# Transformer decoder with several attention stages and quantized feed-forward blocks

A Trainium2 kernel in raw Bass, and a series of changes to it. Each change is traced through the code, then its result is given.

The kernel runs a 32-tile activation through the stages of `ORDER`, keeping the tiles in SBUF in `x_res`. Each stage loops 16 times over two streams, and each stream has its own buffers `S[s]` and its own four PSUM banks `banks[s]`. The sync and scalar queues load inputs and weights, the tensor engine multiplies and transposes, and the vector, scalar and GpSimd engines do norms, copies, activations and row scales. Engines are ordered by named signals with one semaphore per stream; `Signal.value` turns the per-iteration numbers in `COUNTS` into the threshold of each wait on such a signal. Within the vector engine and within GpSimd, `OwnSteps` counts the engine's own finished instructions on one more semaphore.

## The inputs

The reference program's inputs, by name, type and shape:

~~~text
x: float32 [32, 128, 256]
ctx_1024: float32 [32, 128, 256]
mask_BxSxS2_bk1: bool [32, 128, 128]
mask_SxS2_bk0: bool [128, 128]
L0_attn_Wq: float32 [256, 256]
L0_attn_bq: float32 [256]
L0_attn_Wk: float32 [256, 256]
L0_attn_bk: float32 [256]
L0_attn_Wv: float32 [256, 256]
L0_attn_bv: float32 [256]
L0_attn_Wo: float32 [256, 256]
L0_attn_bo: float32 [256]
L0_ffn_w_gate: float32 [704, 256]
L0_ffn_w_up: float32 [704, 256]
L0_ffn_w_down: float32 [256, 704]
L1_attn_ln1_g: float32 [256]
L1_attn_ln1_b: float32 [256]
L1_attn_ln2_g: float32 [256]
L1_attn_ln2_b: float32 [256]
L1_attn_Wqkv: float32 [256, 768]
L1_attn_Wo: float32 [256, 256]
L1_attn_W1: float32 [256, 1024]
L1_attn_b1: float32 [1024]
L1_attn_W2: float32 [1024, 256]
L1_attn_b2: float32 [256]
L1_xattn_wq: float32 [256, 256]
L1_xattn_bq: float32 [256]
L1_xattn_wk: float32 [256, 256]
L1_xattn_bk: float32 [256]
L1_xattn_wv: float32 [256, 256]
L1_xattn_bv: float32 [256]
L1_xattn_wo: float32 [256, 256]
L1_xattn_bo: float32 [256]
L1_ffn_w_gate: float32 [768, 256]
L1_ffn_w_up: float32 [768, 256]
L1_ffn_w_down: float32 [256, 768]
~~~

## The kernel

This version passes the check below. Parts that the changes do not touch are left out, as marked.

~~~python
from contextlib import ExitStack
import numpy as np
import concourse.bass as bass
from concourse import mybir
F32 = mybir.dt.float32
F16 = mybir.dt.float16
BF16 = mybir.dt.bfloat16
U32 = mybir.dt.uint32
U8 = mybir.dt.uint8
ALU = mybir.AluOpType
ACT = mybir.ActivationFunctionType
AX = mybir.AxisListType
P = 128
D = 256
KD = D // P
HEADS = 16
DH = D // HEADS
SLOT = 32
PER = P // SLOT
QUADS = HEADS // PER
NB = 32
STREAMS = 2
ITER = NB // STREAMS
# ... lines 24 to 26 left out
FG = 1024
FGC = FG // P
F8 = 768
F8C = F8 // P
EPS = 1e-5
Q_SCALE = DH ** -0.5
MASK_ADD = -10000.0
MASK_OUT = -float(2 ** 100)
ROUND = 1.5 * 2 ** 23
ROUND4 = 1.5 * 2 ** 22
TIES_DOWN = 1.0 - 2.0 ** -24
QMAX16 = 32767.0
TINY = 1e-12
ATTENTION = dict(stats=1, scale=1, xn=1, xT_ps=1, xT=1, qk_ps=1, qT=1, kT=1, kbd=1, v=1, s_ps=4, shift=4,
                 prob=4, pT_ps=4, pT=4, o_ps=1, oT=1, otok_ps=1, o=1, onT_ps=1, onT=1, out_ps=1, x_new=1)
COUNTS = {
    "self": dict(ATTENTION, xbias=1),
    "cross": dict(ATTENTION, maskf=1, kbd=0, kT=0, xT_ps=0, xT=0, onT_ps=0, onT=0, out_ps=0),
    "ffn4": dict(stats=1, scale=1, xn=1, xT_ps=1, xT=1, gu_ps=1, act=1, h=1, hT_ps=1, hT=1, out_ps=1, x_new=1),
    "rope": dict(ATTENTION, stats=2, scale=2, kT=0, qkrot=1, qkT_ps=1),
    "gelu": dict(stats=1, scale=1, xn=1, xT_ps=1, xT=1, hT_ps=2, hT=1, out_ps=1, xbias=1, x_new=1),
    "cross2": dict(ATTENTION, xbias=1),
    "q_in": dict(stats=1, scale=1),
    "q_up": dict(xn=1, xT_ps=1, xT=1, gu_ps=1, act=1, mx=1),
    "q_gate": dict(h=1, act=1, mx=1),
    "q_mul": dict(xload=1, gu_ps=1, act=1, mx=1),
    "q_down": dict(h=1, hT_ps=1, hT=1, out_ps=1, x_new=1),
}
ORDER = ["self", "cross", "ffn4", "rope", "gelu", "cross2", "q_in", "q_up", "q_gate", "q_mul", "q_down"]
class Signal:
    def __init__(self, name, sems, stages):
        self.name, self.sems, self.stages = name, sems, stages
    def value(self, stage, i, n):
        before = sum(ITER * COUNTS[s].get(self.name, 0) for s in self.stages[:self.stages.index(stage)])
        return i * COUNTS[stage].get(self.name, 0) + (before + n)
    def total(self, stage):
        return self.value(stage, ITER, 0)
class OwnSteps:
    def __init__(self, engine, sem):
        self.engine, self.sem, self.base, self.n = engine, sem, 0, 0
    def step(self, instruction):
        instruction.then_inc(self.sem, 1)
        self.n += 1
        return self.base + self.n
    def wait(self, value):
        self.engine.wait_ge(self.sem, value)
    def loop(self, i, each):
        self.start, self.each = self.base + self.n, each
        self.base, self.n = i * each + self.start, 0
    def end(self):
        assert self.n == self.each, (self.n, self.each)
        self.base, self.n = self.start + ITER * self.each, 0
def decoder(nc, w, out, stages=ORDER):
    ctx = ExitStack()
    with ctx:
        def sb(name, shape, dt=F32):
            return ctx.enter_context(nc.sbuf_tensor(name, shape, dt))
        def sem(name):
            return ctx.enter_context(nc.semaphore(name))
# ... lines 86 to 99 left out
        minus_half = sb("minus_half", [P, 1])
        amax = sb("amax", [P, 2, NB])
        gmax = sb("gmax", [P, 2])
        gall = sb("gall", [P, 2])
        qs = sb("qs", [P, 5, 2])
        round_col = sb("round_col", [P, 1])
        settled = sb("settled", [P, 1])
        eps_col, quarter = sb("eps_col", [P, 1]), sb("quarter", [P, 1])
        at = [0]
        def cut(n):
            v = arena[:, at[0]:at[0] + n]
            at[0] += n
            return v
        S = [dict() for _ in range(STREAMS)]
# ... lines 114 to 147 left out
        def attention_weights(r):
            return (r[:, 0:1024].rearrange("p (k n) -> p k n", k=KD), r[:, 1024:2048].rearrange("p (k n) -> p k n", k=KD),
                    r[:, 2048:2560].rearrange("p (k n) -> p k n", k=KD), r[:, 2560:3072].rearrange("p (k n) -> p k n", k=KD))
# ... lines 151 to 154 left out
        banks = [ctx.enter_context(nc.psum_tensor(f"banks{s}", [P, 4, 512], F32)) for s in range(STREAMS)]
# ... lines 156 to 170 left out
        def wait(eng, stage, name, s, i, n):
            eng.wait_ge(sg[name].sems[s], sg[name].value(stage, i, n))
        def raised(name, s, instruction):
            instruction.then_inc(sg[name].sems[s], 1)
        has = lambda st: st in stages
        kinds = [k for k in ("self", "cross", "ffn4", "rope", "gelu", "cross2") if has(k)]
        both = range(STREAMS)
        WQ = [("g4", F4, True), ("u4", F4, True), ("d4", D, True), ("g8", F8, False), ("u8", F8, False), ("d8", D, False)]
        params = []
        for n in ("bv0", "bo0", "g1", "b1n", "g2", "b2n", "b2", "bv3", "bo3"):
            params.append((rows[n][:, :], w[n].partition_broadcast(P)))
        for n in ("bq0", "bk0", "bq3", "bk3"):
            params.append((cols[n][:, :], w[n]))
        params.append((b1_col[:, :], w["b1"]))
        params.append((mask2_u8[:, :].bitcast(U32), w["mask2"]))
        n_params = len(params)
        weight_transposes, weight_copies, copies_before = [], [], []
        places = {"g4": (w4, 0), "u4": (w4, F4), "g8": (w8, 0), "u8": (w8, F8), "d4": (w4d, 0), "d8": (w8d, 0)}
        bank = lambda k: banks[k // 4][:, k % 4, :]
        for name, nrow, _ in WQ:
            width = w[name].shape[1]
# ... lines 192 to 216 left out
        def _(sp):
            for n, (name, nrow, _) in enumerate(WQ):
                if n:
                    sp.wait_ge(raw_used, n)
                src = w[name]
                width = src.shape[1]
                full = nrow // P
                view = raw[:, 0:(nrow + P - 1) // P * width].rearrange("p (m k) -> p m k", k=width)
                sp.dma_start(view[:, 0:full, :], src[0:full * P, :].rearrange("(m p) k -> p m k", p=P)).then_inc(raw_in, 16)
                if nrow % P:
                    sp.dma_start(view[0:nrow - full * P, full, :], src[full * P:nrow, :]).then_inc(raw_in, 16)
                if n == 0:
                    sp.dma_start(x_res[:, :, :], w["x"].rearrange("b p d -> p b d")).then_inc(x_in, 16)
            if has("cross"):
                with sp.Fori(0, ITER) as i:
                    for s in both:
                        t = i * 2 + s
                        wait(sp, "cross", "s_ps", s, i, 0)
                        sp.wait_ge(consts, 5)
                        for j in range(PER):
                            sp.dma_start(S[s]["kbd"][SLOT * j:SLOT * j + DH, :, j, :],
                                         w["ctxT"].rearrange("(c j d) t -> d c j t", j=PER, d=DH)[:, :, j, bass.ds(t * P, P)])\
                              .then_inc(kv_in[s], 16)
                        sp.dma_start(S[s]["ctx"], w["ctx"][bass.ds(t, 1), :, :].rearrange("b p d -> p (b d)")).then_inc(kv_in[s], 16)
                        sp.dma_start(S[s]["mask_u8"][:, :].bitcast(U32), w["mask1"][bass.ds(t, 1), :, :].rearrange("b p d -> p (b d)"))\
                          .then_inc(kv_in[s], 16)
            if has("gelu"):
                if has("self"):
                    for s in both:
                        sp.wait_ge(sg["x_new"].sems[s], sg["x_new"].total("self"))
                sp.wait_ge(wa_in, 16 * 4)
                sp.dma_start(w_g1, w["W1"].rearrange("(k p) n -> p k n", p=P)).then_inc(wa_in, 16)
                sp.dma_start(w_g2, w["W2"].rearrange("(k p) n -> p k n", p=P)).then_inc(wa_in, 16)
            if has("cross2"):
                if has("rope"):
                    for s in both:
                        sp.wait_ge(sg["x_new"].sems[s], sg["x_new"].total("rope"))
                for dst, n in zip(att_w["cross2"], ("wq3", "wk3", "wv3", "wo3")):
                    sp.dma_start(dst, w[n].rearrange("(k p) n -> p k n", p=P)).then_inc(wb_in, 16)
                if has("gelu"):
                    for s in both:
                        sp.wait_ge(sg["x_new"].sems[s], sg["x_new"].total("gelu"))
                with sp.Fori(0, ITER) as i:
                    for s in both:
                        t = i * 2 + s
                        wait(sp, "cross2", "qk_ps", s, i, 0)
                        sp.dma_start(S[s]["ctxT"],
                                     w["ctxT"].rearrange("(k p) t -> p k t", p=P)[:, :, bass.ds(t * P, P)])\
                          .then_inc(kv_in[s], 16)
            if has("q_down"):
                with sp.Fori(0, ITER) as i:
                    for s in both:
                        wait(sp, "q_down", "x_new", s, i, 1)
                        sp.dma_start(out[bass.ds(i * 2 + s, 1), :, :].rearrange("b p d -> p (b d)"),
                                     x_res[:, bass.ds(i * 2 + s, 1), :].rearrange("p b d -> p (b d)")).then_inc(stored, 16)
                sp.wait_ge(stored, 16 * NB)
            else:
                for s in both:
                    sp.wait_ge(sg["x_new"].sems[s], sg["x_new"].total(stages[-1]))
                sp.dma_start(out.rearrange("b p d -> p b d"), x_res[:, :, :]).then_inc(stored, 16)
                sp.wait_ge(stored, 16)
        @block.gpsimd
        def _(pool):
            own = OwnSteps(pool, pool_steps)
            g = nc.gpsimd
            t = own.step(g.memset(ident[:, :], 0.0))
            t = own.step(g.memset(ident_h[:, :], 0.0))
            t = own.step(g.memset(ident_b[:, :], 0.0))
            t = own.step(g.memset(causal[:, :], 0.0))
            g.memset(round_col[:, :], ROUND)
            g.memset(minus_half[:, :], -0.5)
            g.memset(eps_col[:, :], EPS)
            g.memset(quarter[:, :], Q_SCALE)
            own.wait(t)
            for m in (ident, ident_h, ident_b):
                own.step(g.affine_select(out=m[:, :], in_=m[:, :], compare_op=ALU.not_equal, fill=1.0, base=0,
                                         pattern=[[-1, P]], channel_multiplier=1))
            t = own.step(g.affine_select(out=causal[:, :], in_=causal[:, :], compare_op=ALU.is_ge, fill=MASK_OUT, base=0,
                                         pattern=[[-1, P]], channel_multiplier=1))
            own.wait(t)
            g.memset(S[0]["ve"][:, :], 1.0).then_inc(consts, 1)
            pool.wait_ge(raw_used, len(WQ))
            for s in both:
                g.memset(S[s]["kbd"], 0.0)
                g.memset(S[s]["qkpad"], 0.0)
                g.memset(S[s]["vaug"], 0.0).then_inc(consts, 1)
                pool.wait_ge(consts, 2 + 2 * s)
                g.memset(S[s]["vaug"][:, :, DH:DH + 1], 1.0).then_inc(consts, 1)
            def row_scale(stage, s, i, n):
                wait(pool, stage, "stats", s, i, n)
                t = own.step(g.tensor_tensor(S[s]["ve"][:, :], S[s]["mv"][:, 1:2], eps_col[:, :], ALU.add))
                own.wait(t)
                if stage == "cross":
                    t = own.step(g.tensor_tensor(S[s]["ve"][:, :], S[s]["ve"][:, :], minus_half[:, :], ALU.pow))
                    own.wait(t)
                    raised("scale", s, g.tensor_tensor(S[s]["rstd"][:, :], S[s]["ve"][:, :], quarter[:, :], ALU.mult))
                else:
                    raised("scale", s, g.tensor_tensor(S[s]["rstd"][:, :], S[s]["ve"][:, :], minus_half[:, :], ALU.pow))
            pool.wait_ge(params_in, 16 * n_params)
            for st in stages:
                if st in ("self", "rope", "cross2"):
                    with pool.Fori(0, ITER) as i:
# ... lines 319 to 322 left out
                        if st != "rope":
                            for s in both:
                                wait(pool, st, "xn", s, i, 1)
                                xt = x_res[:, bass.ds(i * 2 + s, 1), :].rearrange("p b d -> p (b d)")
                                raised("xbias", s, g.tensor_tensor(xt, xt, rows["bo0" if st == "self" else "bo3"][:, :], ALU.add))
                        own.end()
                elif st == "cross":
                    with pool.Fori(0, ITER) as i:
                        own.loop(i, 4)
                        for s in both:
                            row_scale(st, s, i, 1)
                        own.end()
                elif st == "ffn4":
                    with pool.Fori(0, ITER) as i:
                        own.loop(i, 2)
                        for s in both:
                            row_scale(st, s, i, 1)
                        own.end()
                elif st == "gelu":
                    with pool.Fori(0, ITER) as i:
# ... lines 343 to 345 left out
                        for s in both:
                            wait(pool, st, "xn", s, i, 1)
                            xt, yt = (r[:, bass.ds(i * 2 + s, 1), :].rearrange("p b d -> p (b d)") for r in (x_res, y_res))
                            t = own.step(g.tensor_tensor(yt, yt, rows["b2"][:, :], ALU.add))
# ... lines 350 to 352 left out
                elif st == "q_in":
                    with pool.Fori(0, ITER) as i:
# ... lines 355 to 357 left out
                        own.end()
                    pool.wait_ge(g_row, 1)
                    g.partition_all_reduce(gall[:, 0:1], gmax[:, 0:1], P, bass.bass_isa.ReduceOp.max).then_inc(g_all, 1)
                elif st == "q_up":
                    pool.wait_ge(g_row, 2)
                    g.partition_all_reduce(gall[:, 0:2], gmax[:, 0:2], P, bass.bass_isa.ReduceOp.max).then_inc(g_all, 1)
                elif st == "q_gate":
                    pool.wait_ge(g_row, 3)
                    g.partition_all_reduce(gall[:, 0:1], gmax[:, 0:1], P, bass.bass_isa.ReduceOp.max).then_inc(g_all, 1)
                elif st == "q_mul":
                    pool.wait_ge(g_row, 4)
                    g.partition_all_reduce(gall[:, 0:1], gmax[:, 0:1], P, bass.bass_isa.ReduceOp.max).then_inc(g_all, 1)
        @block.scalar
        def _(act):
            for dst, src in params:
                act.dma_start(dst, src).then_inc(params_in, 16)
            def copy(dst, src):
                return nc.scalar.activation(dst, src, ACT.Copy)
            for dst, n in zip(att_w["self"], ("wq0", "wk0", "wv0", "wo0")):
                act.dma_start(dst, w[n].rearrange("(k p) n -> p k n", p=P)).then_inc(wa_in, 16)
            if has("rope"):
                for dst, n in zip((att_w["rope"][0], att_w["rope"][2], att_w["rope"][3]), ("wqk2", "wv2", "wo2")):
# ... lines 380 to 382 left out
            for st in stages:
                if st in ("self", "cross", "rope", "cross2"):
                    with act.Fori(0, ITER) as i:
                        if st != "cross":
                            for s in both:
                                wait(act, st, "xT_ps", s, i, 1)
                                raised("xT", s, copy(S[s]["xT"].rearrange("p c t -> p (c t)"), banks[s][:, 0, 0:D]))
                        if st == "rope":
# ... lines 391 to 393 left out
                        if st in ("cross", "rope"):
                            for s in both:
                                wait(act, st, "qk_ps" if st == "cross" else "qkT_ps", s, i, 1)
                                raised("qT", s, copy(S[s]["qT"].rearrange("p c t -> p (c t)"), banks[s][:, 1, :]))
                        if st != "cross":
# ... lines 399 to 433 left out
                elif st == "gelu":
                    with act.Fori(0, ITER) as i:
                        for s in both:
                            wait(act, st, "xT_ps", s, i, 1)
                            raised("xT", s, copy(S[s]["xT"].rearrange("p c t -> p (c t)"), banks[s][:, 0, 0:D]))
                        for s in both:
# ... lines 440 to 445 left out
                elif st == "q_up":
                    with act.Fori(0, ITER) as i:
                        for s in both:
                            wait(act, st, "xT_ps", s, i, 1)
                            copy(y_res[:, bass.ds(i * 2 + s, 1), :].rearrange("p b d -> p (b d)"), banks[s][:, 0, 0:D])
                            raised("xT", s, copy(S[s]["q8xT"].rearrange("p c t -> p (c t)"), banks[s][:, 0, 0:D]))
                        for s in both:
                            wait(act, st, "gu_ps", s, i, 1)
                            gt = gate[:, bass.ds(i * 2 + s, 1), :].rearrange("p b f -> p (b f)")
                            raised("act", s, copy(gt, banks[s][:, 1:3, :].rearrange("p b f -> p (b f)")[:, 0:F8]))
                elif st == "q_gate":
                    with act.Fori(0, ITER) as i:
                        for s in both:
                            wait(act, st, "h", s, i, 1)
                            raised("act", s, nc.scalar.activation(S[s]["q8b"], S[s]["q8a"], ACT.Sigmoid))
                elif st == "q_mul":
                    act.wait_ge(g_scale, 3)
                    with act.Fori(0, ITER) as i:
                        for s in both:
                            wait(act, st, "gu_ps", s, i, 0)
                            raised("xload", s, copy(S[s]["q8xT"].rearrange("p c t -> p (c t)"),
                                                    y_res[:, bass.ds(i * 2 + s, 1), :].rearrange("p b d -> p (b d)")))
                        for s in both:
                            wait(act, st, "gu_ps", s, i, 1)
                            wait(act, st, "mx", s, i, 0)
                            raised("act", s, nc.scalar.activation(S[s]["q8a"], banks[s][:, 1:3, :].rearrange("p b f -> p (b f)")[:, 0:F8],
                                                                  ACT.Identity, bias=round_col[:, :], scale=qs[:, 2, 1:2]))
                elif st == "q_down":
                    with act.Fori(0, ITER) as i:
# ... lines 475 to 478 left out
        def _(dve):
            own = OwnSteps(dve, dve_steps)
            v = nc.vector
            def global_scales(number, which):
                own.wait(own.base + own.n)
                n = len(which)
                v.tensor_reduce(gmax[:, 0:n], amax[:, 0:n, :], AX.X, ALU.max).then_inc(g_row, 1)
                dve.wait_ge(g_all, number)
                for k, q in enumerate(which):
                    t = own.step(v.tensor_scalar(qs[:, q, 0:1], gall[:, k:k + 1], 1.0 / QMAX16, TINY, ALU.mult, ALU.max))
                    own.wait(t)
                    v.reciprocal(qs[:, q, 1:2], qs[:, q, 0:1]).then_inc(g_scale, 1)
                dve.wait_ge(g_scale, {1: 1, 2: 3, 3: 4, 4: 5}[number])
            def block_scales(src, nblk, size, amax_t, scale_t, inv_t, levels, ties):
                t = own.step(v.tensor_reduce(amax_t, src.rearrange("p (b e) -> p b e", e=size), AX.X, ALU.max,
                                             apply_absolute_value=True))
                own.wait(t)
                t = own.step(v.tensor_scalar(scale_t, amax_t, 1.0 / levels, TINY, ALU.mult, ALU.max))
                own.wait(t)
                t = own.step(v.reciprocal(inv_t, scale_t))
                own.wait(t)
                t = own.step(v.tensor_scalar(inv_t, inv_t, ties, None, ALU.mult))
                own.wait(t)
# ... lines 502 to 516 left out
            for n, (name, nrow, is4) in enumerate(WQ):
# ... lines 518 to 532 left out
                else:
# ... lines 534 to 540 left out
                    own.wait(t)
                    v.tensor_tensor(view(src), view(y), spread(sc), ALU.mult).then_inc(raw_q, 1)
                for k, (dst, src_ps) in enumerate(weight_copies[n]):
                    dve.wait_ge(raw_t, copies_before[n] + k + 1)
# ... lines 545 to 547 left out
                    else:
                        own.step(last)
            dve.wait_ge(params_in, 16 * n_params)
            for n in ("bq0", "bq3"):
                own.step(v.tensor_scalar(cols[n][:, :], cols[n][:, :], Q_SCALE, None, ALU.mult))
# ... lines 553 to 555 left out
            dve.wait_ge(x_in, 16)
            dve.wait_ge(consts, 5)
            def tile(r, i, s):
                return r[:, bass.ds(i * 2 + s, 1), :].rearrange("p b d -> p (b d)")
            def norm(st, i, n, src, dst, name):
                ts = [own.step(v.bn_stats(S[s]["bn"][:, :], src(s))) for s in both]
                own.wait(ts[1])
                v.tensor_copy(settled[:, :], S[1]["bn"][:, 0:1])
                for s in both:
                    raised("stats", s, v.bn_aggr(S[s]["mv"][:, :], S[s]["bn"][:, :]))
                ts = []
                for s in both:
                    wait(dve, st, "scale", s, i, n)
                    wait(dve, st, "stats", s, i, n)
                    ins = v.tensor_scalar(dst(s), src(s) if dst(s).ndim == 2 else src(s).rearrange("p (h e) -> p h e", h=HEADS),
                                          S[s]["mv"][:, 0:1], S[s]["rstd"][:, 0:1], ALU.subtract, ALU.mult)
                    if name:
                        raised(name, s, ins)
                    else:
                        ts.append(own.step(ins))
                return ts
            for st in stages:
                if st in ("self", "cross", "rope", "cross2"):
                    if st == "rope":
                        dve.wait_ge(wb_in, 16 * 5)
                    with dve.Fori(0, ITER) as i:
                        own.loop(i, {"self": 12, "cross": 12, "rope": 26, "cross2": 12}[st])
                        xs = lambda s: tile(x_res, i, s)
                        ys = lambda s: tile(y_res, i, s)
                        if st == "cross":
                            norm(st, i, 1, xs, lambda s: S[s]["qkpad"][:, 0:HEADS, 0:DH], "xn")
                            for s in both:
                                dve.wait_ge(kv_in[s], (i + 1) * (16 * (PER + 2)))
                                raised("maskf", s, v.tensor_scalar(S[s]["maskf"][:, :], S[s]["mask_u8"][:, :], MASK_ADD, None, ALU.mult))
                                raised("v", s, v.tensor_copy(S[s]["vaug"][:, :, 0:DH], S[s]["ctx"].rearrange("p (h e) -> p h e", h=HEADS)))
                        elif st == "rope":
                            ts = norm(st, i, 1, xs, ys, None)
                            own.wait(ts[1])
                            v.tensor_copy(settled[:, :], S[1]["mv"][:, 0:1])
                            ts = norm(st, i, 2, ys, lambda s: S[s]["xn"], None)
                            for s in both:
                                own.wait(ts[s])
                                ts[s] = own.step(v.tensor_tensor(S[s]["xn"], S[s]["xn"], rows["g1"][:, :], ALU.mult))
                            for s in both:
                                own.wait(ts[s])
# ... lines 601 to 662 left out
                        own.end()
                elif st == "ffn4":
                    with dve.Fori(0, ITER) as i:
                        own.loop(i, 2 + 2 * (10 + 10))
                        xs = lambda s: tile(x_res, i, s)
                        ts = [own.step(v.bn_stats(S[s]["bn"][:, :], xs(s))) for s in both]
                        own.wait(ts[1])
                        v.tensor_copy(settled[:, :], S[1]["bn"][:, 0:1])
                        for s in both:
                            raised("stats", s, v.bn_aggr(S[s]["mv"][:, :], S[s]["bn"][:, :]))
                        for s in both:
                            b = S[s]
                            wait(dve, st, "scale", s, i, 1)
                            wait(dve, st, "stats", s, i, 1)
                            t = own.step(v.tensor_scalar(b["xn"], xs(s), b["mv"][:, 0:1], b["rstd"][:, 0:1], ALU.subtract, ALU.mult))
                            own.wait(t)
# ... lines 679 to 682 left out
                        for s in both:
                            b = S[s]
                            wait(dve, st, "gu_ps", s, i, 1)
                            wait(dve, st, "act", s, i, 1)
                            halves = b["hid"].rearrange("p (b f) -> p b f", b=2)
# ... lines 688 to 769 left out
                elif st == "q_mul":
# ... lines 771 to 789 left out
                    for s in both:
                        wait(dve, st, "mx", s, ITER - 1, 1)
                    global_scales(4, (4,))
                elif st == "q_down":
# ... lines 794 to 808 left out
        def _(pe):
# ... lines 810 to 816 left out
                    last.then_inc(raw_t, 1)
                if n + 1 < len(WQ):
                    pe.wait_ge(raw_used, n + 1)
            pe.wait_ge(raw_used, len(WQ))
            pe.wait_ge(consts, 5)
            pe.wait_ge(mask2_ready, 1)
            pe.wait_ge(wa_in, 16 * 4)
            for st in stages:
                if st in ("self", "cross", "rope", "cross2"):
                    mask_w, idm = {"self": (None, None), "cross": (None, ident_h), "rope": (causal, ident_b),
                                   "cross2": (mask2, ident_b)}[st]
                    if st == "rope":
                        pe.wait_ge(wb_in, 16 * 5)
                    if st == "cross2":
                        pe.wait_ge(wb_in, 16 * ((5 if has("rope") else 0) + 4))
                    with pe.Fori(0, ITER) as i:
                        for s in both:
                            b, ps = S[s], banks[s]
                            wait(pe, st, "xn", s, i, 1)
                            if st == "cross":
                                for c in range(QUADS):
# ... lines 838 to 844 left out
                        if st != "cross":
                            wq, wk, wv, _ = att_w[st]
                            for s in both:
                                b, ps = S[s], banks[s]
                                wait(pe, st, "xT", s, i, 1)
                                src = b["xT"]
                                if st == "cross2":
                                    pe.wait_ge(kv_in[s], (i + 1) * 16 + (16 * (PER + 2) * ITER if has("cross") else 0))
                                    src = b["ctxT"]
                                if st == "rope":
# ... lines 855 to 875 left out
                        def scores(s, c):
                            b, ps = S[s], banks[s]
                            masked = st != "self"
                            last = mm(ps[:, 2 + c % 2, :], b["qT"][:, c, :], b["kbd"][:, c].rearrange("p j t -> p (j t)"),
                                      start=True, stop=not masked)
                            if masked:
                                m = b["maskf"] if st == "cross" else mask_w
                                last = mm(ps[:, 2 + c % 2, :], idm[:, :], m[:, :].unsqueeze(1).to_broadcast([P, PER, P]),
                                          start=False, stop=True)
                            raised("s_ps", s, last)
                        def weighted(s, c):
                            b, ps = S[s], banks[s]
                            for j in range(PER):
                                last = mm(ps[SLOT * j:SLOT * (j + 1), 0, c * P:(c + 1) * P], b["vaug"][:, c * PER + j, :],
                                          b["pT"][:, c % 2, j, :], start=True, stop=True)
                            return last
# ... lines 892 to 967 left out
                elif st == "gelu":
                    pe.wait_ge(wa_in, 16 * 6)
                    with pe.Fori(0, ITER) as i:
                        for s in both:
                            b, ps = S[s], banks[s]
                            wait(pe, st, "xn", s, i, 1)
                            for k in range(KD):
                                last = tr(ps[:, 0, k * P:(k + 1) * P], b["xn"][:, k * P:(k + 1) * P], ident[:, :])
                            raised("xT_ps", s, last)
                        for s in both:
                            b, ps = S[s], banks[s]
                            wait(pe, st, "xT", s, i, 1)
                            for c in range(FGC):
                                for k in range(KD):
# ... lines 982 to 991 left out
                elif st == "q_up":
                    with pe.Fori(0, ITER) as i:
                        for s in both:
                            b, ps = S[s], banks[s]
                            wait(pe, st, "xn", s, i, 1)
                            for k in range(KD):
                                last = tr(ps[:, 0, k * P:(k + 1) * P], b["q8x"][:, k * P:(k + 1) * P], ident[:, :])
                            raised("xT_ps", s, last)
                        for s in both:
                            b, ps = S[s], banks[s]
                            wait(pe, st, "xT", s, i, 1)
                            for a in range(3):
                                for k in range(KD):
                                    last = mm(ps[:, 1 + a, :], b["q8xT"][:, k, :], w8[:, k, a * 512:(a + 1) * 512],
                                              start=k == 0, stop=k == KD - 1)
                            raised("gu_ps", s, last)
                elif st == "q_mul":
                    with pe.Fori(0, ITER) as i:
                        for s in both:
                            b, ps = S[s], banks[s]
                            wait(pe, st, "xload", s, i, 1)
                            wait(pe, st, "act", s, i, 0)
                            for a, n in ((0, 512), (1, 256)):
# ... lines 1015 to 1032 left out
def kernel(**inputs):
    import concourse.bacc as bacc
    from concourse.bass_utils import run_bass_kernel_spmd
    a = {k: np.asarray(v) for k, v in inputs.items()}
    def heads_apart(m):
        m = m.reshape(m.shape[:-1] + (HEADS, DH))
        out = np.zeros(m.shape[:-1] + (SLOT,), m.dtype)
        out[..., :DH] = m
        return out.reshape(m.shape[:-2] + (HEADS * SLOT,))
    freq = (10000.0 ** -(np.arange(0, DH, 2, dtype=np.float32) / np.float32(DH))).astype(np.float32)
    theta = np.arange(P, dtype=np.float32)[:, None] * freq[None, :]
    scales = np.repeat(np.array([Q_SCALE, 1.0], np.float32), HEADS)[None, :, None]
    cos, sin = (np.broadcast_to(f(theta)[:, None, :], (P, 2 * HEADS, DH // 2)) * scales for f in (np.cos, np.sin))
    data = {
        "x": a["x"], "ctx": a["ctx_1024"], "ctxT": a["ctx_1024"].transpose(2, 0, 1).reshape(D, NB * P),
        "mask1": a["mask_BxSxS2_bk1"].view(np.uint32), "mask2": a["mask_SxS2_bk0"].view(np.uint32),
        "wq0": heads_apart(a["L0_attn_Wq"].T), "wk0": heads_apart(a["L0_attn_Wk"].T), "wv0": a["L0_attn_Wv"].T,
        "wo0": a["L0_attn_Wo"].T, "bq0": heads_apart(a["L0_attn_bq"]).reshape(QUADS, P).T, "bk0": heads_apart(a["L0_attn_bk"]).reshape(QUADS, P).T,
        "bv0": a["L0_attn_bv"], "bo0": a["L0_attn_bo"],
        "g4": a["L0_ffn_w_gate"], "u4": a["L0_ffn_w_up"], "d4": a["L0_ffn_w_down"],
        "g1": a["L1_attn_ln1_g"], "b1n": a["L1_attn_ln1_b"], "g2": a["L1_attn_ln2_g"], "b2n": a["L1_attn_ln2_b"],
        "wqk2": a["L1_attn_Wqkv"][:, :2 * D], "wv2": a["L1_attn_Wqkv"][:, 2 * D:], "wo2": a["L1_attn_Wo"],
        "W1": a["L1_attn_W1"], "b1": a["L1_attn_b1"].reshape(FGC, P).T, "W2": a["L1_attn_W2"], "b2": a["L1_attn_b2"],
        "wq3": heads_apart(a["L1_xattn_wq"].T), "wk3": heads_apart(a["L1_xattn_wk"].T), "wv3": a["L1_xattn_wv"].T,
        "wo3": a["L1_xattn_wo"].T, "bq3": heads_apart(a["L1_xattn_bq"]).reshape(QUADS, P).T, "bk3": heads_apart(a["L1_xattn_bk"]).reshape(QUADS, P).T,
        "bv3": a["L1_xattn_bv"], "bo3": a["L1_xattn_bo"],
        "g8": a["L1_ffn_w_gate"], "u8": a["L1_ffn_w_up"], "d8": a["L1_ffn_w_down"],
        "cos": np.repeat(cos.reshape(P, D), 2, axis=1), "sin": sin.reshape(P, D),
    }
    data = {k: np.ascontiguousarray(v) for k, v in data.items()}
    nc = bacc.Bacc("TRN2", target_bir_lowering=False, num_devices=1)
    w = {k: nc.dram_tensor(f"in_{k}", v.shape, mybir.dt.from_np(v.dtype), kind="ExternalInput").ap() for k, v in data.items()}
    out = nc.dram_tensor("out", (NB, P, D), F32, kind="ExternalOutput").ap()
# ... lines 1066 to 1069 left out
~~~

## The check

Each version is built for the chip and then run in the instruction-level simulator with its race detector on. The run must end, and the outputs must be finite and agree with the reference within bounds. A version can fail by a data race (a PSUM bank conflict among them), a semaphore race, a deadlock, NaN or inf, wrong values, a read of memory that it has not written, or a refusal by the build. The simulator fills memory that was never written with NaN and refuses most reads of bytes that still belong to an earlier tile.

## Change 1, to the kernel above

~~~diff
--- before.py
+++ after.py
@@ -365,6 +365,13 @@
                     pool.wait_ge(g_row, 3)
                     g.partition_all_reduce(gall[:, 0:1], gmax[:, 0:1], P, bass.bass_isa.ReduceOp.max).then_inc(g_all, 1)
                 elif st == "q_mul":
+                    for s in both:
+                        pool.wait_ge(sg["xT"].sems[s], sg["xT"].total("q_up"))
+                    with pool.Fori(0, ITER) as i:
+                        for s in both:
+                            wait(pool, st, "gu_ps", s, i, 0)
+                            raised("xload", s, g.tensor_copy(S[s]["q8xT"].rearrange("p c t -> p (c t)"),
+                                                             y_res[:, bass.ds(i * 2 + s, 1), :].rearrange("p b d -> p (b d)")))
                     pool.wait_ge(g_row, 4)
                     g.partition_all_reduce(gall[:, 0:1], gmax[:, 0:1], P, bass.bass_isa.ReduceOp.max).then_inc(g_all, 1)
         @block.scalar
@@ -461,10 +468,6 @@
                 elif st == "q_mul":
                     act.wait_ge(g_scale, 3)
                     with act.Fori(0, ITER) as i:
-                        for s in both:
-                            wait(act, st, "gu_ps", s, i, 0)
-                            raised("xload", s, copy(S[s]["q8xT"].rearrange("p c t -> p (c t)"),
-                                                    y_res[:, bass.ds(i * 2 + s, 1), :].rearrange("p b d -> p (b d)")))
                         for s in both:
                             wait(act, st, "gu_ps", s, i, 1)
                             wait(act, st, "mx", s, i, 0)
~~~

The change moves the `q_mul` reload of `q8xT` from `y_res` off the scalar engine and onto GpSimd, which first waits for the `q_up` total of `xT`. Two things are to be checked: whether that `xT` total also covers the scalar engine's earlier writes of `y_res`, and whether the `gu_ps` wait keeps each reload behind the matmuls that still read `q8xT`.

In `q_up` the scalar engine issues, per stream and iteration, the copy into `y_res` and then the copy into `q8xT` that carries `raised("xT", ...)`. `COUNTS` gives `xT` one raise in `self`, `ffn4`, `rope`, `gelu`, `cross2` and `q_up`, so `total("q_up")` is 6 * 16 = 96, the raise of the last `q_up` iteration. The Trainium skill's page "PSUM — Partial Sum Buffer" states that ScalarE's queue is strict FIFO, that matmuls complete in program order and that engine-attached increments fire on completion. At 96 on both semaphores all 32 `y_res` tiles are written.

`gu_ps` counts in `ffn4`, `q_up` and `q_mul`, so `wait(pool, st, "gu_ps", s, i, 0)` asks for 32 + i. Count 32 sits on the last of six `q_up` matmuls; each further count closes one `q_mul` iteration. PE waits for `xload` to reach i + 1, so reload i falls after the old reads and before the new ones.

Both buffers are in SBUF, which GpSimd can reach. All its reloads are issued before `pool.wait_ge(g_row, 4)`, so no wait circles.

Verdict: it passes the check.

Result: the version passed the check.

## Change 2, to the kernel above

~~~diff
--- before.py
+++ after.py
@@ -182,7 +182,7 @@
         for n in ("bq0", "bk0", "bq3", "bk3"):
             params.append((cols[n][:, :], w[n]))
         params.append((b1_col[:, :], w["b1"]))
-        params.append((mask2_u8[:, :].bitcast(U32), w["mask2"]))
+        params.append((mask2_u8[:, :], w["mask2"]))
         n_params = len(params)
         weight_transposes, weight_copies, copies_before = [], [], []
         places = {"g4": (w4, 0), "u4": (w4, F4), "g8": (w8, 0), "u8": (w8, F8), "d4": (w4d, 0), "d8": (w8d, 0)}
@@ -238,7 +238,7 @@
                                          w["ctxT"].rearrange("(c j d) t -> d c j t", j=PER, d=DH)[:, :, j, bass.ds(t * P, P)])\
                               .then_inc(kv_in[s], 16)
                         sp.dma_start(S[s]["ctx"], w["ctx"][bass.ds(t, 1), :, :].rearrange("b p d -> p (b d)")).then_inc(kv_in[s], 16)
-                        sp.dma_start(S[s]["mask_u8"][:, :].bitcast(U32), w["mask1"][bass.ds(t, 1), :, :].rearrange("b p d -> p (b d)"))\
+                        sp.dma_start(S[s]["mask_u8"][:, :], w["mask1"][bass.ds(t, 1), :, :].rearrange("b p d -> p (b d)"))\
                           .then_inc(kv_in[s], 16)
             if has("gelu"):
                 if has("self"):
@@ -591,7 +591,6 @@
                         elif st == "rope":
                             ts = norm(st, i, 1, xs, ys, None)
                             own.wait(ts[1])
-                            v.tensor_copy(settled[:, :], S[1]["mv"][:, 0:1])
                             ts = norm(st, i, 2, ys, lambda s: S[s]["xn"], None)
                             for s in both:
                                 own.wait(ts[s])
@@ -1045,7 +1044,7 @@
     cos, sin = (np.broadcast_to(f(theta)[:, None, :], (P, 2 * HEADS, DH // 2)) * scales for f in (np.cos, np.sin))
     data = {
         "x": a["x"], "ctx": a["ctx_1024"], "ctxT": a["ctx_1024"].transpose(2, 0, 1).reshape(D, NB * P),
-        "mask1": a["mask_BxSxS2_bk1"].view(np.uint32), "mask2": a["mask_SxS2_bk0"].view(np.uint32),
+        "mask1": a["mask_BxSxS2_bk1"].view(np.uint8), "mask2": a["mask_SxS2_bk0"].view(np.uint8),
         "wq0": heads_apart(a["L0_attn_Wq"].T), "wk0": heads_apart(a["L0_attn_Wk"].T), "wv0": a["L0_attn_Wv"].T,
         "wo0": a["L0_attn_Wo"].T, "bq0": heads_apart(a["L0_attn_bq"]).reshape(QUADS, P).T, "bk0": heads_apart(a["L0_attn_bk"]).reshape(QUADS, P).T,
         "bv0": a["L0_attn_bv"], "bo0": a["L0_attn_bo"],
~~~

The change passes both masks from the host and through their DMAs as bytes instead of `U32` words, and removes the `settled` copy between the two norms of `rope`. Two things are to be checked: whether the `mask_u8` and `mask2_u8` DMAs agree with their sources in shape and dtype, and whether `own.wait(ts[1])` alone orders the first norm's accesses of `y_res` and `mv` before the second's.

On the tile side `.bitcast(U32)` turned 128 bytes per row into 32 words; on the host `.view(np.uint32)` did the same to the sources. The diff removes both for `mask1` and for `mask2`, and `mybir.dt.from_np(v.dtype)` now declares the inputs as uint8. Each DMA therefore moves 128 rows of 128 bytes between equal shapes and equal dtypes, and asks no cast of the sync or scalar queue. The number of DMAs stays: PER + 2 = 6 per iteration, 96 on `kv_in`, and 15 in `params`.

The first norm of `rope` ends in two `tensor_scalar` instructions, both steps of `own`, which read `mv` and write `y_res`. Each step adds 1, so `own.wait(ts[1])` passes only when both have completed. The Trainium skill's page "VectorE: DVE Perf Modes" says that a same-engine read after write needs such a semaphore. The second norm's `bn_stats` reads `y_res` and its `bn_aggr` overwrites `mv` behind that wait.

The removed copy was no step, so the count of 26 in `own.loop` still holds.

Verdict: it passes the check.

Result: the version passed the check.

## Change 3, on top of change 2

This one passes the check and is taken as given; some later changes start from it.

~~~diff
--- before.py
+++ after.py
@@ -68,8 +68,10 @@
         instruction.then_inc(self.sem, 1)
         self.n += 1
         return self.base + self.n
-    def wait(self, value):
+    def wait(self, value, apart=None):
         self.engine.wait_ge(self.sem, value)
+        if apart is not None:
+            self.engine.wait_ge(apart, 1)
     def loop(self, i, each):
         self.start, self.each = self.base + self.n, each
         self.base, self.n = i * each + self.start, 0
@@ -103,8 +105,6 @@
         gall = sb("gall", [P, 2])
         qs = sb("qs", [P, 5, 2])
         round_col = sb("round_col", [P, 1])
-        settled = sb("settled", [P, 1])
-        eps_col, quarter = sb("eps_col", [P, 1]), sb("quarter", [P, 1])
         at = [0]
         def cut(n):
             v = arena[:, at[0]:at[0] + n]
@@ -244,7 +244,6 @@
                 if has("self"):
                     for s in both:
                         sp.wait_ge(sg["x_new"].sems[s], sg["x_new"].total("self"))
-                sp.wait_ge(wa_in, 16 * 4)
                 sp.dma_start(w_g1, w["W1"].rearrange("(k p) n -> p k n", p=P)).then_inc(wa_in, 16)
                 sp.dma_start(w_g2, w["W2"].rearrange("(k p) n -> p k n", p=P)).then_inc(wa_in, 16)
             if has("cross2"):
@@ -285,8 +284,6 @@
             t = own.step(g.memset(causal[:, :], 0.0))
             g.memset(round_col[:, :], ROUND)
             g.memset(minus_half[:, :], -0.5)
-            g.memset(eps_col[:, :], EPS)
-            g.memset(quarter[:, :], Q_SCALE)
             own.wait(t)
             for m in (ident, ident_h, ident_b):
                 own.step(g.affine_select(out=m[:, :], in_=m[:, :], compare_op=ALU.not_equal, fill=1.0, base=0,
@@ -304,12 +301,12 @@
                 g.memset(S[s]["vaug"][:, :, DH:DH + 1], 1.0).then_inc(consts, 1)
             def row_scale(stage, s, i, n):
                 wait(pool, stage, "stats", s, i, n)
-                t = own.step(g.tensor_tensor(S[s]["ve"][:, :], S[s]["mv"][:, 1:2], eps_col[:, :], ALU.add))
+                t = own.step(g.tensor_scalar(S[s]["ve"][:, :], S[s]["mv"][:, 1:2], EPS, None, ALU.add))
                 own.wait(t)
                 if stage == "cross":
                     t = own.step(g.tensor_tensor(S[s]["ve"][:, :], S[s]["ve"][:, :], minus_half[:, :], ALU.pow))
                     own.wait(t)
-                    raised("scale", s, g.tensor_tensor(S[s]["rstd"][:, :], S[s]["ve"][:, :], quarter[:, :], ALU.mult))
+                    raised("scale", s, g.tensor_scalar(S[s]["rstd"][:, :], S[s]["ve"][:, :], Q_SCALE, None, ALU.mult))
                 else:
                     raised("scale", s, g.tensor_tensor(S[s]["rstd"][:, :], S[s]["ve"][:, :], minus_half[:, :], ALU.pow))
             pool.wait_ge(params_in, 16 * n_params)
@@ -331,6 +328,11 @@
                         own.loop(i, 4)
                         for s in both:
                             row_scale(st, s, i, 1)
+                        for s in both:
+                            pool.wait_ge(kv_in[s], (i + 1) * (16 * (PER + 2)))
+                            raised("maskf", s, g.tensor_scalar(S[s]["maskf"][:, :], S[s]["mask_u8"][:, :], MASK_ADD, None, ALU.mult))
+                            wait(pool, st, "o_ps", s, i, 0)
+                            raised("v", s, g.tensor_copy(S[s]["vaug"][:, :, 0:DH], S[s]["ctx"].rearrange("p (h e) -> p h e", h=HEADS)))
                         own.end()
                 elif st == "ffn4":
                     with pool.Fori(0, ITER) as i:
@@ -559,9 +561,8 @@
                 return r[:, bass.ds(i * 2 + s, 1), :].rearrange("p b d -> p (b d)")
             def norm(st, i, n, src, dst, name):
                 ts = [own.step(v.bn_stats(S[s]["bn"][:, :], src(s))) for s in both]
-                own.wait(ts[1])
-                v.tensor_copy(settled[:, :], S[1]["bn"][:, 0:1])
                 for s in both:
+                    own.wait(ts[s], params_in)
                     raised("stats", s, v.bn_aggr(S[s]["mv"][:, :], S[s]["bn"][:, :]))
                 ts = []
                 for s in both:
@@ -584,10 +585,6 @@
                         ys = lambda s: tile(y_res, i, s)
                         if st == "cross":
                             norm(st, i, 1, xs, lambda s: S[s]["qkpad"][:, 0:HEADS, 0:DH], "xn")
-                            for s in both:
-                                dve.wait_ge(kv_in[s], (i + 1) * (16 * (PER + 2)))
-                                raised("maskf", s, v.tensor_scalar(S[s]["maskf"][:, :], S[s]["mask_u8"][:, :], MASK_ADD, None, ALU.mult))
-                                raised("v", s, v.tensor_copy(S[s]["vaug"][:, :, 0:DH], S[s]["ctx"].rearrange("p (h e) -> p h e", h=HEADS)))
                         elif st == "rope":
                             ts = norm(st, i, 1, xs, ys, None)
                             own.wait(ts[1])
@@ -665,9 +662,8 @@
                         own.loop(i, 2 + 2 * (10 + 10))
                         xs = lambda s: tile(x_res, i, s)
                         ts = [own.step(v.bn_stats(S[s]["bn"][:, :], xs(s))) for s in both]
-                        own.wait(ts[1])
-                        v.tensor_copy(settled[:, :], S[1]["bn"][:, 0:1])
-                        for s in both:
+                        for s in both:
+                            own.wait(ts[s], params_in)
                             raised("stats", s, v.bn_aggr(S[s]["mv"][:, :], S[s]["bn"][:, :]))
                         for s in both:
                             b = S[s]
@@ -819,7 +815,8 @@
             pe.wait_ge(raw_used, len(WQ))
             pe.wait_ge(consts, 5)
             pe.wait_ge(mask2_ready, 1)
-            pe.wait_ge(wa_in, 16 * 4)
+            if has("self"):
+                pe.wait_ge(wa_in, 16 * 4)
             for st in stages:
                 if st in ("self", "cross", "rope", "cross2"):
                     mask_w, idm = {"self": (None, None), "cross": (None, ident_h), "rope": (causal, ident_b),
~~~

## Change 4, on top of change 3

~~~diff
--- before.py
+++ after.py
@@ -367,6 +367,13 @@
                     pool.wait_ge(g_row, 3)
                     g.partition_all_reduce(gall[:, 0:1], gmax[:, 0:1], P, bass.bass_isa.ReduceOp.max).then_inc(g_all, 1)
                 elif st == "q_mul":
+                    for s in both:
+                        pool.wait_ge(sg["xT"].sems[s], sg["xT"].total("q_up"))
+                    with pool.Fori(0, ITER) as i:
+                        for s in both:
+                            wait(pool, st, "gu_ps", s, i, 0)
+                            raised("xload", s, g.tensor_copy(S[s]["q8xT"].rearrange("p c t -> p (c t)"),
+                                                             y_res[:, bass.ds(i * 2 + s, 1), :].rearrange("p b d -> p (b d)")))
                     pool.wait_ge(g_row, 4)
                     g.partition_all_reduce(gall[:, 0:1], gmax[:, 0:1], P, bass.bass_isa.ReduceOp.max).then_inc(g_all, 1)
         @block.scalar
@@ -463,10 +470,6 @@
                 elif st == "q_mul":
                     act.wait_ge(g_scale, 3)
                     with act.Fori(0, ITER) as i:
-                        for s in both:
-                            wait(act, st, "gu_ps", s, i, 0)
-                            raised("xload", s, copy(S[s]["q8xT"].rearrange("p c t -> p (c t)"),
-                                                    y_res[:, bass.ds(i * 2 + s, 1), :].rearrange("p b d -> p (b d)")))
                         for s in both:
                             wait(act, st, "gu_ps", s, i, 1)
                             wait(act, st, "mx", s, i, 0)
~~~

The change hands the `q_mul` copy from `y_res` into `q8xT` to GpSimd, behind a wait for the `q_up` total of `xT`, and drops it from the scalar engine. Two things are to be checked: whether the `gu_ps` count awaited means that the matmuls reading the old `q8xT` have finished, and whether the `xT` total means that every `y_res` tile has been written.

`gu_ps` is counted once per iteration in `ffn4`, `q_up` and `q_mul`. The value for `q_mul` is therefore 16 + 16 + i, and GpSimd's first reload waits for 32. In `q_up` the raise is attached to the last of 3 * 2 matmuls that read `q8xT`, and the Trainium skill's page "TensorE: Matmul & The Clock Gate" states that matmuls complete in program order. At 32 all `q_up` reads of that stream are over; at 32 + i, those of `q_mul` iteration i - 1 are too. In the other direction, `wait(pe, st, "xload", s, i, 1)` keeps iteration i's matmuls behind reload i.

The scalar engine writes a `y_res` tile and, next in its strict FIFO queue, the `q8xT` copy that raises `xT` on completion. Six stages up to `q_up` count one `xT` each, so the awaited total is 96 per stream. It is reached by the sixteenth such copy, with 16 tiles of `y_res` behind it.

Reload 0 waits for counts that `q_up` completes, and reload i needs matmuls fed by reload i - 1. The chain advances, and `pool.wait_ge(g_row, 4)` stands after the whole loop.

Verdict: it passes the check.

Result: the version passed the check.

## Change 5, to the kernel above

~~~diff
--- before.py
+++ after.py
@@ -285,8 +285,6 @@
             t = own.step(g.memset(causal[:, :], 0.0))
             g.memset(round_col[:, :], ROUND)
             g.memset(minus_half[:, :], -0.5)
-            g.memset(eps_col[:, :], EPS)
-            g.memset(quarter[:, :], Q_SCALE)
             own.wait(t)
             for m in (ident, ident_h, ident_b):
                 own.step(g.affine_select(out=m[:, :], in_=m[:, :], compare_op=ALU.not_equal, fill=1.0, base=0,
@@ -304,7 +302,7 @@
                 g.memset(S[s]["vaug"][:, :, DH:DH + 1], 1.0).then_inc(consts, 1)
             def row_scale(stage, s, i, n):
                 wait(pool, stage, "stats", s, i, n)
-                t = own.step(g.tensor_tensor(S[s]["ve"][:, :], S[s]["mv"][:, 1:2], eps_col[:, :], ALU.add))
+                t = own.step(g.tensor_scalar(S[s]["ve"][:, :], S[s]["mv"][:, 1:2], EPS, None, ALU.add))
                 own.wait(t)
                 if stage == "cross":
                     t = own.step(g.tensor_tensor(S[s]["ve"][:, :], S[s]["ve"][:, :], minus_half[:, :], ALU.pow))
~~~

The change drops the memsets of `eps_col` and `quarter` and makes the first add in `row_scale` a `tensor_scalar` with `EPS` as an immediate. Two things are to be checked: whether the new add yields the same `ve` and still counts as one step of `own`, and whether every buffer that `row_scale` reads in `cross`, `quarter` included, has been written by then.

The new instruction adds `EPS` to `mv[:, 1:2]` and writes `ve`, the same sum that `eps_col` gave, since that column held `EPS` in all 128 partitions. It is still wrapped in `own.step`. In `cross` two streams with an add and a `pow` make 4 steps, as `own.loop(i, 4)` declares; in `ffn4` two adds make 2. The removed memsets were not steps, so no count moves.

`row_scale` now reads `mv`, `ve` and `minus_half`, whose memset stays. In `cross` it also runs `raised("scale", s, g.tensor_tensor(S[s]["rstd"][:, :], S[s]["ve"][:, :], quarter[:, :], ALU.mult))`, a line the diff leaves alone. The only write of `quarter` was `g.memset(quarter[:, :], Q_SCALE)`, which the diff deletes; the buffer is still allocated by `sb`.

`self` comes first in `ORDER` and takes the `else` branch, which does not touch `quarter`. The first `row_scale` of `cross`, stream 0 of iteration 0, multiplies by memory that was never written. A chip would scale the queries by whatever bytes lie there.

Verdict: it reads memory that it has not written, or goes out of bounds.

Result: the version read memory that it had not written, or went out of bounds.

~~~text
RuntimeError: Attempt to read data for sbuf tensor quarter (id: 39) accessed memory that's uninitialized
~~~

## Change 6, on top of change 3

~~~diff
--- before.py
+++ after.py
@@ -367,6 +367,13 @@
                     pool.wait_ge(g_row, 3)
                     g.partition_all_reduce(gall[:, 0:1], gmax[:, 0:1], P, bass.bass_isa.ReduceOp.max).then_inc(g_all, 1)
                 elif st == "q_mul":
+                    for s in both:
+                        pool.wait_ge(sg["xT"].sems[s], sg["xT"].total("q_up"))
+                    with pool.Fori(0, ITER) as i:
+                        for s in both:
+                            wait(pool, st, "gu_ps", s, i, 0)
+                            raised("xload", s, g.tensor_copy(S[s]["q8xT"].rearrange("p c t -> p (c t)"),
+                                                             y_res[:, bass.ds(i * 2 + s, 1), :].rearrange("p b d -> p (b d)")))
                     pool.wait_ge(g_row, 4)
                     g.partition_all_reduce(gall[:, 0:1], gmax[:, 0:1], P, bass.bass_isa.ReduceOp.max).then_inc(g_all, 1)
         @block.scalar
@@ -463,10 +470,6 @@
                 elif st == "q_mul":
                     act.wait_ge(g_scale, 3)
                     with act.Fori(0, ITER) as i:
-                        for s in both:
-                            wait(act, st, "gu_ps", s, i, 0)
-                            raised("xload", s, copy(S[s]["q8xT"].rearrange("p c t -> p (c t)"),
-                                                    y_res[:, bass.ds(i * 2 + s, 1), :].rearrange("p b d -> p (b d)")))
                         for s in both:
                             wait(act, st, "gu_ps", s, i, 1)
                             wait(act, st, "mx", s, i, 0)
@@ -996,6 +999,7 @@
                         for s in both:
                             b, ps = S[s], banks[s]
                             wait(pe, st, "xT", s, i, 1)
+                            wait(pe, st, "mx", s, i, 0)
                             for a in range(3):
                                 for k in range(KD):
                                     last = mm(ps[:, 1 + a, :], b["q8xT"][:, k, :], w8[:, k, a * 512:(a + 1) * 512],
@@ -1043,14 +1047,14 @@
         "x": a["x"], "ctx": a["ctx_1024"], "ctxT": a["ctx_1024"].transpose(2, 0, 1).reshape(D, NB * P),
         "mask1": a["mask_BxSxS2_bk1"].view(np.uint8), "mask2": a["mask_SxS2_bk0"].view(np.uint8),
         "wq0": heads_apart(a["L0_attn_Wq"].T), "wk0": heads_apart(a["L0_attn_Wk"].T), "wv0": a["L0_attn_Wv"].T,
-        "wo0": a["L0_attn_Wo"].T, "bq0": heads_apart(a["L0_attn_bq"]).reshape(QUADS, P).T, "bk0": heads_apart(a["L0_attn_bk"]).reshape(QUADS, P).T,
+        "wo0": a["L0_attn_Wo"].T, "bq0": heads_apart(a["L0_attn_bq"]), "bk0": heads_apart(a["L0_attn_bk"]),
         "bv0": a["L0_attn_bv"], "bo0": a["L0_attn_bo"],
         "g4": a["L0_ffn_w_gate"], "u4": a["L0_ffn_w_up"], "d4": a["L0_ffn_w_down"],
         "g1": a["L1_attn_ln1_g"], "b1n": a["L1_attn_ln1_b"], "g2": a["L1_attn_ln2_g"], "b2n": a["L1_attn_ln2_b"],
         "wqk2": a["L1_attn_Wqkv"][:, :2 * D], "wv2": a["L1_attn_Wqkv"][:, 2 * D:], "wo2": a["L1_attn_Wo"],
-        "W1": a["L1_attn_W1"], "b1": a["L1_attn_b1"].reshape(FGC, P).T, "W2": a["L1_attn_W2"], "b2": a["L1_attn_b2"],
+        "W1": a["L1_attn_W1"], "b1": a["L1_attn_b1"], "W2": a["L1_attn_W2"], "b2": a["L1_attn_b2"],
         "wq3": heads_apart(a["L1_xattn_wq"].T), "wk3": heads_apart(a["L1_xattn_wk"].T), "wv3": a["L1_xattn_wv"].T,
-        "wo3": a["L1_xattn_wo"].T, "bq3": heads_apart(a["L1_xattn_bq"]).reshape(QUADS, P).T, "bk3": heads_apart(a["L1_xattn_bk"]).reshape(QUADS, P).T,
+        "wo3": a["L1_xattn_wo"].T, "bq3": heads_apart(a["L1_xattn_bq"]), "bk3": heads_apart(a["L1_xattn_bk"]),
         "bv3": a["L1_xattn_bv"], "bo3": a["L1_xattn_bo"],
         "g8": a["L1_ffn_w_gate"], "u8": a["L1_ffn_w_up"], "d8": a["L1_ffn_w_down"],
         "cos": np.repeat(cos.reshape(P, D), 2, axis=1), "sin": sin.reshape(P, D),
~~~

The change moves the `q_mul` reload of `q8xT` to GpSimd, adds an `mx` wait before the `q_up` matmuls, and passes `bq0`, `bk0`, `b1`, `bq3` and `bk3` without the host's reshape and transpose. Two things are to be checked: whether the awaited `mx` count is reachable before that iteration's matmuls, and whether these inputs match the shape and element order that the `cols` and `b1_col` DMAs need.

`mx` is counted only from `q_up` on, so `wait(pe, st, "mx", s, i, 0)` asks for i. It is 0 in the first iteration and afterwards needs only raises of earlier iterations, whose matmuls PE has already issued. The wait adds order and changes no data.

`heads_apart` gives `bq0` as a flat vector of 16 * 32 = 512 elements. The matrix `wq0` has its columns in the same order, and `qT[:, c, :]` holds channels 128c to 128c + 127 on the partitions. So `cols["bq0"]` needs element 128c + p at partition p, column c, which `.reshape(QUADS, P).T` produced. The flat source has as many elements as the [128, 4] tile, and the DMA pairs them in order, so partition p, column c receives element 4p + c.

Partition 1, column 0 gets element 4 instead of 1; partition 16, a padding lane that held 0, gets element 64, the first bias of head 2. `b1` is permuted alike: 8p + c in place of 128c + p. Scaling by `Q_SCALE` does not reorder anything. The queries of `self` are already wrong, and `x_res` carries the error through every later stage.

Verdict: it gives wrong values.

Result: the version gave wrong values.

~~~text
output 0 (32, 128, 256): relative error 1.862e-01 (under 2e-2 is asked for); farthest at (1, 39, 1): 8.47368049621582 for 4.038506031036377
~~~

## Change 7, on top of change 3

~~~diff
--- before.py
+++ after.py
@@ -43,11 +43,11 @@
     "self": dict(ATTENTION, xbias=1),
     "cross": dict(ATTENTION, maskf=1, kbd=0, kT=0, xT_ps=0, xT=0, onT_ps=0, onT=0, out_ps=0),
     "ffn4": dict(stats=1, scale=1, xn=1, xT_ps=1, xT=1, gu_ps=1, act=1, h=1, hT_ps=1, hT=1, out_ps=1, x_new=1),
-    "rope": dict(ATTENTION, stats=2, scale=2, kT=0, qkrot=1, qkT_ps=1),
+    "rope": dict(ATTENTION, stats=2, scale=2, qkrot=1, qkT_ps=1),
     "gelu": dict(stats=1, scale=1, xn=1, xT_ps=1, xT=1, hT_ps=2, hT=1, out_ps=1, xbias=1, x_new=1),
     "cross2": dict(ATTENTION, xbias=1),
     "q_in": dict(stats=1, scale=1),
-    "q_up": dict(xn=1, xT_ps=1, xT=1, gu_ps=1, act=1, mx=1),
+    "q_up": dict(xn=1, xT_ps=1, xT=1, xsave=1, gu_ps=1, act=1, mx=1),
     "q_gate": dict(h=1, act=1, mx=1),
     "q_mul": dict(xload=1, gu_ps=1, act=1, mx=1),
     "q_down": dict(h=1, hT_ps=1, hT=1, out_ps=1, x_new=1),
@@ -367,6 +367,13 @@
                     pool.wait_ge(g_row, 3)
                     g.partition_all_reduce(gall[:, 0:1], gmax[:, 0:1], P, bass.bass_isa.ReduceOp.max).then_inc(g_all, 1)
                 elif st == "q_mul":
+                    for s in both:
+                        pool.wait_ge(sg["xT"].sems[s], sg["xT"].total("q_up"))
+                    with pool.Fori(0, ITER) as i:
+                        for s in both:
+                            wait(pool, st, "gu_ps", s, i, 0)
+                            raised("xload", s, g.tensor_copy(S[s]["q8xT"].rearrange("p c t -> p (c t)"),
+                                                             y_res[:, bass.ds(i * 2 + s, 1), :].rearrange("p b d -> p (b d)")))
                     pool.wait_ge(g_row, 4)
                     g.partition_all_reduce(gall[:, 0:1], gmax[:, 0:1], P, bass.bass_isa.ReduceOp.max).then_inc(g_all, 1)
         @block.scalar
@@ -463,10 +470,6 @@
                 elif st == "q_mul":
                     act.wait_ge(g_scale, 3)
                     with act.Fori(0, ITER) as i:
-                        for s in both:
-                            wait(act, st, "gu_ps", s, i, 0)
-                            raised("xload", s, copy(S[s]["q8xT"].rearrange("p c t -> p (c t)"),
-                                                    y_res[:, bass.ds(i * 2 + s, 1), :].rearrange("p b d -> p (b d)")))
                         for s in both:
                             wait(act, st, "gu_ps", s, i, 1)
                             wait(act, st, "mx", s, i, 0)
~~~

The change moves the `q_mul` reload of `q8xT` to GpSimd, removes `kT=0` from the `rope` counts, and adds an `xsave` count to `q_up`. Two things are to be checked: whether `rope` raises `kT` as often as `COUNTS` now says, so that later `kT` waits are met, and whether the `q_up` total of `xT` covers the `y_res` writes that GpSimd then reads.

`Signal.value` adds 16 times each earlier stage's count. In the version it starts from, `kT` counts 1 in `self`, 0 in `cross`, `ffn4`, `rope` and `gelu`, and 1 in `cross2`, so the first `kT` of `cross2` is number 17. Without `kT=0`, `rope` inherits 1 from `ATTENTION`, and the same wait asks for 16 + 16 + 1 = 33. The diff adds no `raised("kT", ...)`, so `rope` still raises none.

The semaphore of a stream stands at 16 after `self` and at 17 once iteration 0 of `cross2` has raised it. Even all 16 iterations would bring it only to 32. The engine at that wait stops for good, and iteration 0 lacks its keys. `scores` cannot complete for it, `s_ps` does not rise, and no later iteration can raise `kT` again.

`xT` keeps its counts: five earlier stages and `q_up` give 96, and each `q_up` raise follows the `y_res` copy in the scalar engine's FIFO. `xsave` is a new name and enters no other signal's sum. GpSimd never comes to the reload, because `cross2` does not end.

Verdict: it deadlocks.

Result: the version deadlocked.

~~~text
DeadlockException: Deadlock detected!
simulate(): machine quiescent with 16 timeline(s) still parked — deadlock:
  core 0 I-2008: parked on SemWait { wait: SyncWait { sync_type: semaphore, id: 146, ant_name: Some("s_ps_a"), wait_mode: sem_ge_reg, wait_value: None, wait_reg: Some("DVE_tmp_2005") }, receive_overhead_ns: 7 }
  core 0 I-2010: parked on DeviceAcquire { device: Engine { engine: DVE, component: WAIT_STAGE }, role: OTHER, parts: DeviceParts { mask: 65535, mode: 0 } }
  core 0 I-2012: parked on DeviceAcquire { device: Engine { engine: DVE, component: WAIT_STAGE }, role: OTHER, parts: DeviceParts { mask: 65535, mode: 0 } }
  core 0 I-3276: parked on SemWait { wait: SyncWait { sync_type: semaphore, id: 112, ant_name: Some("kbd_a"), wait_mode: sem_ge_reg, wait_value: None, wait_reg: Some("PE_tmp_3273") }, receive_overhead_ns: 12 }
[cut]
~~~
